# A change to a kernel

A Trainium2 kernel in raw Bass. Each change is traced through the code before it is run; then its result is given, and at the end why.

## The inputs

The reference program's inputs, by name, type and shape:

~~~text
x: float32 [100000, 64]
src: int32 [25000]
dst: int32 [25000]
edge_attr_64: float32 [25000, 64]
L0_gnn_gate_w: float32 [128, 1]
L0_gnn_gate_b: float32 [1]
L1_gnn_W1: float32 [64, 128]
L1_gnn_as1: float32 [2, 64]
L1_gnn_ad1: float32 [2, 64]
L1_gnn_b1: float32 [128]
L1_gnn_W2: float32 [128, 128]
L1_gnn_as2: float32 [2, 64]
L1_gnn_ad2: float32 [2, 64]
L1_gnn_b2: float32 [64]
L2_gnn_beta: float32 [1]
L3_gnn_Wl: float32 [64, 64]
L3_gnn_bl: float32 [64]
L3_gnn_Wn: float32 [64, 64]
L3_gnn_bn: float32 [64]
~~~

## The kernel

This version passes the check below. Parts that the changes do not touch are left out, as marked.

~~~python
from contextlib import ExitStack
import concourse.bass as bass
from concourse import mybir
F32 = mybir.dt.float32
I32 = mybir.dt.int32
BF16 = mybir.dt.bfloat16
ALU = mybir.AluOpType
ACT = mybir.ActivationFunctionType
AX = mybir.AxisListType.X
NODES, EDGES, D, H = 100000, 25000, 64, 2
P = 125
NJ = NODES // P
ROWS = EDGES + NODES
J = EDGES // P
NC = 8
# ... lines 16 to 18 left out
U = 2
# ... lines 20 to 22 left out
W1ROW, W2ROW = D + 5, 2 * D + 4
NW = W2ROW + 4 + D
# ... lines 25 to 39 left out
    before = chain.n if chain else 0
# ... lines 41 to 66 left out
    before = chain.n if chain else 0
# ... lines 68 to 75 left out
            assert chain.n == per
    if chain:
        chain.base, chain.n = 0, total + (pairs_n - 3) * per
    body(pairs_n, False, True, True)
    body(pairs_n + 1, False, False, True)
def build(nc, x, src, dst, edge_attr, gate_w, gate_b, W1, as1, ad1, b1, W2, as2, ad2, b2, beta, Wl, bl, Wn, bn, out):
    ctx = ExitStack()
    with ctx:
        def sb(name, shape, dt=F32):
            return ctx.enter_context(nc.sbuf_tensor(name, shape, dt))
        def sem(name):
            return ctx.enter_context(nc.semaphore(name))
        def sems(names):
            return [sem(n) for n in names.split()]
        ident = sb("ident", [128, 128])
        eps = sb("eps", [128, 1])
        eps8 = sb("eps8", [128, 1])
        w1_dup = sb("w1_dup", [128, 128])
        w1_t = sb("w1_t", [128, D])
        w1_t_diag = sb("w1_t_diag", [128, 128])
        w2_ext = sb("w2_ext", [128, 132])
# ... lines 97 to 112 stand in the diff
        att_tmp = sb("att_tmp", [128, 4, D])
        wn_diag = sb("wn_diag", [128, 128])
        wl_diag = sb("wl_diag", [128, 128])
# ... lines 116 to 122 stand in the diff
        bn_row = sb("bn_row", [1, D])
        bn_all = sb("bn_all", [P, D])
        bl_row = sb("bl_row", [1, D])
        gw = sb("gw", [P, 2, D])
        gb = sb("gb", [P, 1])
        beta_all = sb("beta_all", [P, 1])
        banks = ctx.enter_context(nc.psum_tensor("banks", [128, 8, 512], F32))
        bank = [banks[:, i, :] for i in range(8)]
        s_v, s_g = sems("s_v s_g")
        v = Chain(nc.vector, s_v)
        pool = Chain(nc.gpsimd, s_g)
        X1 = nc.dram_tensor("x1_rows", [ROWS, W1ROW], F32).ap()
        H2 = nc.dram_tensor("h2_rows", [ROWS, W2ROW], F32).ap()
        X2 = nc.dram_tensor("x2_rows", [ROWS, D], F32).ap()
        X3 = nc.dram_tensor("x3_rows", [ROWS, D], F32).ap()
        NORM = nc.dram_tensor("norm_rows", [NODES, 2], F32).ap()
        PLACES = nc.dram_tensor("edge_places", [2, EDGES], I32).ap()
        ED = nc.dram_tensor("x1_mixed_edge_rows", [EDGES, 2 * D], F32).ap()
        EP = nc.dram_tensor("edge_projections", [EDGES, D], F32).ap()
        SORTED = nc.dram_tensor("sorted_pairs", [2, SORT], I32).ap()
        def plane(name, dt=F32):
            return sb(name, [P, J], dt)
        def plane_all(name, dt=F32):
            t = sb(name, [PALL, J], dt)
            return t[0:PALL, :], t[0:P, :]
        A = sb("edge_rows", [PALL, J * (W1ROW + D)])
        def rows_of(at, width, parts=P):
            return A[0:parts, at:at + J * width].rearrange("p (j w) -> p j w", w=width)
        src_i_all, src_i = plane_all("src_i", I32)
        dst_i_all, dst_i = plane_all("dst_i", I32)
        scat_i_all, scat_i = plane_all("scat_i", I32)
        src_scat_i_all, src_scat_i = plane_all("src_scat_i", I32)
        key_i_all, key_i = plane_all("key_i", I32)
        dst_place_i_all, dst_place_i = plane_all("dst_place_i", I32)
        norm_d = plane("norm_d")
        norm_s_all, norm_s = plane_all("norm_s")
        src_place_i_all, src_place_i = norm_s_all.bitcast(I32), norm_s.bitcast(I32)
        col_i_all, col_i = src_i_all, src_i
        xs_all, xd_all = rows_of(0, D, PALL), rows_of(J * D, D, PALL)
        xs, xd = rows_of(0, D), rows_of(J * D, D)
        own4 = sb("own4", [P, J, 4])
# ... lines 164 to 170 stand in the diff
        def gather(g, to, table, idx, done, cols=range(J)):
            for j in cols:
                g.indirect_dma_start(out=to[:, j, :], out_offset=None, in_=table,
                                     in_offset=bass.IndirectOffsetOnAxis(ap=idx[:, j:j + 1], axis=0)).then_inc(done, 16)
        dens_selfs = sb("dens_selfs", [P, 4 * J])
        dens = [dens_selfs[:, h * J:h * J + J] for h in range(2)]
        selfs = [dens_selfs[:, (2 + h) * J:(3 + h) * J] for h in range(2)]
        bounds = {}
        def last_row(g, rows):
            if rows not in bounds:
                bounds[rows] = g.to_reg(rows - 1)
            return bounds[rows]
        def scatter(g, table, frm, idx, cols, done):
            for j in range(cols):
                g.indirect_dma_start(out=table, out_offset=bass.IndirectOffsetOnAxis(ap=idx[:, j:j + 1], axis=0),
                                     in_=frm[:, j, :] if len(frm.shape) == 3 else frm[:, j:j + 1], in_offset=None,
                                     bounds_check=last_row(g, table.shape[0]), oob_is_err=False).then_inc(done, 16)
        ALL = 16 * J
        s_ends, s_gx = sems("s_ends s_gx")
        s_made, s_const, s_w, s_wd, s_w1sb, s_mixp, s_pads = sems("s_made s_const s_w s_wd s_w1sb s_mixp s_pads")
        loads = [
            (w1_dup[0:D, :], W1), (w1_dup[D:128, :], W1),
            (w2_ext[:, 0:128], W2), (out_w[0:D, :], Wn),
            (att1[:, 0:2, :], as1.unsqueeze(0).to_broadcast([128, H, D])),
            (att1[:, 2:4, :], ad1.unsqueeze(0).to_broadcast([128, H, D])),
            (att2[:, 0:2, :], as2.unsqueeze(0).to_broadcast([128, H, D])),
            (att2[:, 2:4, :], ad2.unsqueeze(0).to_broadcast([128, H, D])),
            (b1_col[:, :], b1.unsqueeze(1)), (b2_row[:, :], b2.unsqueeze(0)), (bn_row[:, :], bn.unsqueeze(0)),
            (bn_all[:, :], bn.unsqueeze(0).to_broadcast([P, D])),
            (bl_row[:, :], bl.unsqueeze(0)),
            (gw[:, :, :], gate_w.rearrange("(s f) o -> o s f", s=2).to_broadcast([P, 2, D])),
            (gb[:, :], gate_b.unsqueeze(0).to_broadcast([P, 1])),
            (beta_all[:, :], beta.unsqueeze(0).to_broadcast([P, 1])),
        ]
        with nc.Block() as block:
            @block.sync
            def _(sp):
                sp.wait_ge(s_pads, 1)
                sp.dma_start(src_i[:, :], edges_of(src)).then_inc(s_ends, 16)
                sp.dma_start(dst_i[:, :], edges_of(dst)).then_inc(s_ends, 16)
                for to, frm in loads:
                    sp.dma_start(to, frm).then_inc(s_w, 16)
                sp.wait_ge(s_made, 1)
                for h in range(2):
                    half = slice(h * D, h * D + D)
# ... lines 216 to 230 stand in the diff
                pool.link(g.affine_select(out=ident[:, :], in_=ident[:, :], compare_op=ALU.not_equal, fill=1.0,
                                          base=0, pattern=[[-1, 128]], channel_multiplier=1))
                g.memset(eps[:, :], EPS)
                g.memset(eps8[:, :], 1e-8).then_inc(s_const, 1)
                g.wait_ge(s_ends, 2 * 16)
                gather(g, xs_all, x, src_i_all, s_gx, range(START[0]))
            @block.vector
            def _(dve):
                for t in (src_i_all, dst_i_all, key_i_all, src_place_i_all):
                    done = dve.memset(t, 0)
                done.then_inc(s_pads, 1)
                for t in (scat_i_all, src_scat_i_all):
# ... lines 243 to 249 stand in the diff
                def centre(rows, m):
                    v.link(dve.tensor_reduce(row_mean[0:rows, :], m, AX, ALU.add))
                    v.link(dve.tensor_scalar(row_mean[0:rows, :], row_mean[0:rows, :], 1.0 / D, None, ALU.mult))
                    v.link(dve.tensor_scalar(m, m, row_mean[0:rows, :], None, ALU.subtract))
                for k in range(4):
                    part = slice((k % H) * D, (k % H) * D + D)
                    v.link(dve.tensor_tensor(att_tmp[:, k, :], w1_dup[:, part], att1[:, k, :], ALU.mult))
                v.link(dve.tensor_reduce(wa[:, :], att_tmp[:, :, :], AX, ALU.add))
                for h in range(2):
                    half = slice(h * D, h * D + D)
                    dve.tensor_copy(wa_pair[half, 4 * h:4 * h + 4], wa[half, :])
                for k in range(4):
                    part = slice((k % H) * D, (k % H) * D + D)
                    v.link(dve.tensor_tensor(att_tmp[:, k, :], w2_ext[:, part], att2[:, k, :], ALU.mult))
                v.link(dve.tensor_reduce(w2_ext[:, 128:132], att_tmp[:, :, :], AX, ALU.add))
                for h in range(H):
                    centre(128, w2_ext[:, h * D:h * D + D])
                v.link(dve.tensor_tensor(w2_mean[:, :], w2_ext[:, 0:D], w2_ext[:, D:128], ALU.add))
                v.link(dve.tensor_scalar(w2_mean[:, :], w2_mean[:, :], 0.5, None, ALU.mult))
                dve.wait_ge(s_mixp, 1)
                v.link(dve.tensor_copy(w1_t[:, :], bank[0][:, 0:D]))
                for h in range(H):
                    half = slice(h * D, h * D + D)
                    done = dve.tensor_copy(w1_t_diag[half, half], w1_t[half, :])
                done.then_inc(s_w1sb, 1)
                dve.wait_ge(s_mixp, 2)
                y_cols = slice(W2ROW + 4, NW)
                v.link(dve.tensor_copy(heads_w[:, :], bank[3][:, 0:W2ROW]))
                v.link(dve.tensor_copy(node_w[0:D, 0:W2ROW], bank[1][0:D, 0:W2ROW]))
                v.link(dve.tensor_copy(node_w[0:D, W2ROW:W2ROW + 4], wa[0:D, :]))
                v.link(dve.tensor_tensor(node_w[0:D, y_cols], bank[1][0:D, W2ROW:W2ROW + D], ident[0:D, 0:D], ALU.add))
                centre(D, node_w[0:D, y_cols])
                v.link(dve.tensor_tensor(out_w[0:D, :], out_w[0:D, :], ident[0:D, 0:D], ALU.add))
                centre(D, out_w[0:D, :])
                v.link(dve.memset(bias_row[:, :], 0.0))
                v.link(dve.tensor_copy(bias_row[:, 0:W2ROW], bank[2][0:1, 0:W2ROW]))
                centre(1, b2_row[:, :])
                for cols in (slice(0, D), slice(D, 2 * D)):
                    v.link(dve.tensor_tensor(bias_row[:, cols], bias_row[:, cols], b2_row[:, :], ALU.add))
                v.link(dve.tensor_tensor(bias_row[:, y_cols], bank[2][0:1, W2ROW:W2ROW + D], b2_row[:, :], ALU.add))
# ... lines 290 to 303 stand in the diff
            def _(pe):
                pe.wait_ge(s_w, 16 * len(loads))
                pe.wait_ge(s_const, 1)
                pe.transpose(bank[0][:, 0:D], w1_dup[0:D, :], ident[0:D, 0:D]).then_inc(s_mixp, 1)
                pe.wait_ge(s_w1sb, 1)
                pe.matmul(bank[3][:, 0:W2ROW], w1_t_diag[:, :], w2_ext[:, :], start=True, stop=True)
                for rows, w in ((bank[1][0:D, :], w1_t[:, :]), (bank[2][0:1, :], b1_col[:, :])):
                    pe.matmul(rows[:, 0:W2ROW], w, w2_ext[:, :], start=True, stop=True)
                    done = pe.matmul(rows[:, W2ROW:W2ROW + D], w, w2_mean[:, :], start=True, stop=True)
                done.then_inc(s_mixp, 1)
        def rowbuf(name, width, n=U):
            return [sb(f"{name}{u}", [P, NC, width]) for u in range(n)]
        def rowbuf_all(name, width):
            pair = [sb(f"{name}{u}", [PALL, NC, width]) for u in range(U)]
            return pair, [t[0:P] for t in pair]
        n_in, n_c, n_sq = rowbuf("n_in", D), rowbuf("n_c", D), rowbuf("n_sq", D)
        n_out_all, n_out = rowbuf_all("n_out", D)
        r_h2 = rowbuf("r_h2", W2ROW)
        r_x2_all, r_x2 = rowbuf_all("r_x2", D)
        r_x3, r_x3_all = r_x2, r_x2_all
        n_t = [sb(f"n_t{u}", [128, NC // 2 * P]) for u in range(U)]
# ... lines 325 to 327 left out
        e_dup = [sb(f"e_dup{u}", [P, NC, 2, D]) for u in range(U)]
        NCH = NJ // NC
        def phase(name, names, double=""):
            made = {n: sem(f"s_{name}_{n}") for n in names.split()}
            made.update({n: [sem(f"s_{name}_{n}{u}") for u in range(U)] for n in double.split()})
            return type(name, (), made)
        def flat(t):
            return t.rearrange("p c f -> p (c f)")
        def wide(t, width=D):
            return t.unsqueeze(2).to_broadcast([P, t.shape[1], width])
        def cols3(t):
            return t.rearrange("p (c f) -> p c f", f=D)
        def is_first(i):
            return isinstance(i, int) and i == 0
        def is_at(i, n):
            return isinstance(i, int) and i == n
        def h2_slot(c):
            return bank[4 + c // 3][0:P, c % 3 * W2ROW:c % 3 * W2ROW + W2ROW]
        def rows_dma(sp, to, frm, done):
            for part in (slice(0, SPLIT), slice(SPLIT, P)):
                sp.dma_start(to[part, :], frm[part, :]).then_inc(done, 16)
# ... lines 349 to 366 stand in the diff
            def store(i):
                for u in range(U):
                    sp.wait_ge(sn.terms, 4 * i + 2 * u + 2)
                    rows_dma(sp, node_rows(X1[EDGES:ROWS], i, u, W1ROW), flat(r_x1[u][:, :, :]), sn.x1_out[u])
                    sp.wait_ge(sn.row, 4 * i + 2 * u + 2)
                    rows_dma(sp, node_rows(H2[EDGES:ROWS], i, u, W2ROW), flat(r_h2[u][:, :, :]), sn.h2_out[u])
            def store_x2(i):
                for u in range(U):
                    sp.wait_ge(sn.x2, 2 * i + u + 1)
                    rows_dma(sp, node_rows(X2[EDGES:ROWS], i, u, D), flat(r_x2[u][:, :, :]), sn.x2_out[u])
            def load_next(i):
                for u in range(U):
                    sp.wait_ge(sn.centred, 2 * i + u + 1)
                    load(i + 1, u)
            for u in range(U):
                load(0, u)
            load_next(0)
            load_next(1)
            with nc.sync.Fori(2, NPAIRS - 1) as i:
                store(i - 2)
                load_next(i)
# ... lines 388 to 394 left out
        def nodes_dve(dve):
            def body(i, a, b, c):
# ... lines 397 to 401 left out
                if c:
                    for u in range(U):
                        if not is_at(i, 2):
                            dve.wait_ge(sn.x1_out[u], ROWS_DONE * k)
                        dve.tensor_copy(r_x1[u][:, :, 0:D], x1_in[u][:, :, 0:D]).then_inc(sn.x1_rows, 1)
                if b:
                    for u in range(U):
# ... lines 409 to 413 left out
                        dve.tensor_tensor(x1_in[u][:, :, 0:D], n_c[u][:, :, :], wide(n_r[u][:, :]), ALU.mult).then_inc(sn.x1, 1)
# ... lines 415 to 432 left out
        def nodes_act(act):
            def body(i, a, b, c):
# ... lines 435 to 439 left out
                for u in range(U):
                    if c:
                        act.wait_ge(sn.x1_rows, 2 * k + u + 1)
                        for h in range(2):
                            act.wait_ge(sn.product, 4 * k + 2 * u + h + 1)
                            y = product[h][:, :, :, W2ROW + 4:NW]
                            nc.scalar.copy(half(r_x1[u][:, :, D + 1:W1ROW], h), product[h][:, :, :, W2ROW:W2ROW + 4]).then_inc(sn.terms, 1)
# ... lines 447 to 449 left out
                                act.wait_ge(sn.h2_out[u], ROWS_DONE * k)
                            nc.scalar.copy(half(e_dup[u][:, :, 0, :], h), y)
                            nc.scalar.copy(half(r_h2[u][:, :, :], h), product[h][:, :, :, 0:W2ROW]).then_inc(sn.row, 1)
                    if b:
                        act.wait_ge(sn.turned, 2 * j + u + 1)
                        transposed_act(u).then_inc(sn.turned_sb, 1)
                if a:
                    for u in range(U):
                        act.wait_ge(sn.centred, 2 * i + u + 1)
                        nc.scalar.activation(flat(n_sq[u][:, :, :]), flat(n_c[u][:, :, :]), ACT.Square, scale=D ** -0.5).then_inc(sn.squares, 1)
                if c:
                    for u in range(U):
                        act.wait_ge(sn.var2, 2 * k + u + 1)
                        nc.scalar.activation(n_sd2[u][:, :], n_var2[u][:, :], ACT.Sqrt, bias=eps[0:P, :]).then_inc(sn.dev2, 1)
            skewed3(nc.scalar, NPAIRS, body)
        def nodes_pe(pe):
            def body(i, a, b, c):
                j, k = i - 1, i - 2
                for u in range(U):
                    if c:
                        pe.wait_ge(sn.turned_sb, 2 * k + u + 1)
# ... lines 471 to 479 stand in the diff
                        transposed_rows(pe, x1_in[u], u).then_inc(sn.turned, 1)
            skewed3(nc.tensor, NPAIRS, body)
        assert ROWS // P // NC % 2
        sx3 = phase("x3", "squares var dev x3", "loaded stored")
        X3CH = ROWS // P // NC
        def x3_sp(sp):
            def load(i, u):
                rows_dma(sp, flat(r_x2[u][:, :, :]), node_rows(X2, i, u, D), sx3.loaded[u])
            def store(i, u):
                rows_dma(sp, node_rows(X3, i, u, D), flat(n_out[u][:, :, :]), sx3.stored[u])
            for u in range(U):
                load(0, u)
            with nc.sync.Fori(1, X3CH // 2) as i:
                for u in range(U):
                    sp.wait_ge(sx3.x3, 2 * i - 1 + u)
                    load(i, u)
                    store(i - 1, u)
            for u in range(U):
                sp.wait_ge(sx3.x3, X3CH - 2 + u)
                if u < X3CH % 2:
# ... lines 500 to 518 left out
        def x3_act(act):
            def body(i, us):
                for u in us:
                    act.wait_ge(sx3.loaded[u], ROWS_DONE * i + ROWS_DONE)
                    nc.scalar.activation(flat(n_sq[u][:, :, :]), flat(r_x2[u][:, :, :]), ACT.Square, scale=D ** -0.5).then_inc(sx3.squares, 1)
# ... lines 524 to 531 left out
        def out_load(sp, i, q):
            for u in range(U):
                if not is_first(i) and not is_at(i, 1):
                    sp.wait_ge(so.turned, 2 * i - 3 + u)
                rows_dma(sp, flat(o_in[q][u][:, :, :]), node_rows(X3[EDGES:ROWS], i, u, D), so_loaded[q][u])
        def out_store(sp, i, q):
            for u in range(U):
                sp.wait_ge(so.row, 2 * i + u + 1)
                rows_dma(sp, node_rows(out, i, u, D), flat(o_out[q][u][:, :, :]), so_stored[q][u])
# ... lines 541 to 551 left out
        def out_pe(pe):
            def body(i, q, a, b):
                if b:
                    for u in range(U):
# ... lines 556 to 559 left out
                        for c in range(NC // 2):
                            done = pe.matmul(y_bank(1 - q, u)[:, c * 128:(c + 1) * 128], n_t[u][:, c * P:(c + 1) * P], wn_pair[:, :],
                                             start=False, stop=c == NC // 2 - 1)
                        done.then_inc(so.y, 1)
                if a:
                    for u in range(U):
                        pe.wait_ge(so_loaded[q][u], ROWS_DONE // 2 * (i - q) + ROWS_DONE)
                        for c in range(NC // 2):
                            done = pe.transpose(bank[5 + u][:, c * P:(c + 1) * P], flat(o_in[q][u][:, 2 * c:2 * c + 2, :]), ident[0:P, 0:P])
                        done.then_inc(so.turned, 1)
            skewed_by_two(nc.tensor, NPAIRS, body)
        def out_act(act):
            def body(i, q, a, b):
                if b:
                    for u in range(U):
                        act.wait_ge(so.y, 2 * i - 1 + u)
                        nc.scalar.activation(flat(n_sq[u][:, :, :]), y_bank(1 - q, u), ACT.Square, scale=D ** -0.5).then_inc(so.squares, 1)
                        if not is_at(i, 1) and not is_at(i, 2):
                            act.wait_ge(so.row, 2 * i - 5 + u)
                        nc.scalar.copy(e_dup[u][:, :, 1 - q, :], cols3(y_bank(1 - q, u))).then_inc(so.copied, 1)
                if a:
                    for u in range(U):
                        act.wait_ge(so.turned, 2 * i + u + 1)
                        nc.scalar.copy(n_t[u][:, :], bank[5 + u][:, 0:NC // 2 * P]).then_inc(so.turned_sb, 1)
# ... lines 584 to 588 left out
        def out_dve(dve, start, end):
            def body(k, q, first):
                at = 4 * k + 2 * q + 1
                for u in range(U):
                    dve.wait_ge(so.squares, at + u)
                    dve.tensor_reduce(n_var[u][:, :], n_sq[u][:, :, :], AX, ALU.add).then_inc(so.var, 1)
                for u in range(U):
                    dve.wait_ge(so.dev, at + u)
# ... lines 597 to 599 left out
                    dve.wait_ge(so.copied, at + u)
# ... lines 601 to 632 left out
        def tall(row):
            return row[:, :].unsqueeze(1).to_broadcast([P, NC, D])
# ... lines 635 to 650 left out
        def transpose_pe(pe, frm, rows, cols):
            crossings["pe"] += 1
            pe.wait_ge(s_tin, crossings["pe"])
            pe.transpose(crossings["bank"][0:cols, 0:rows], frm, ident[0:rows, 0:rows]).then_inc(s_tout, 1)
        def segments_dve(dve):
# ... lines 656 to 662 left out
            transpose_dve(dve, dve.tensor_copy(cross_in[0:P, :], reach_f[:, J - 1:J].to_broadcast([P, 128])))
            v.link(dve.tensor_copy(pass_f_t[:, :], crossings["bank"][:, 0:P]))
            dve.tensor_scalar(pen_f_t[:, :], pass_f_t[:, :], 1.0, -LOW, ALU.subtract, ALU.mult)
            transpose_dve(dve, dve.tensor_copy(cross_in[0:P, :], reach_r[:, 0:1].to_broadcast([P, 128])))
            v.link(dve.tensor_copy(pass_r_t[:, :], crossings["bank"][:, 0:P]))
# ... lines 668 to 674 left out
                transpose_dve(dve, dve.tensor_tensor_scan(crossed[0:n, P - 1::-1], pass_r_t[0:n, ::-1], crossings["bank"][0:n, P - 1::-1], 0.0, ALU.mult, ALU.add))
# ... lines 676 to 681 left out
            v.link(dve.tensor_copy(to, crossings["bank"][0:P, 0:n]))
# ... lines 683 to 685 left out
        def over_segments(dve, kind, ws):
# ... lines 687 to 699 left out
            at, n = 0 if kind == "hold" else J - 1, len(ws)
            for k, w in enumerate(ws):
                done = dve.tensor_copy(ends[:, k:k + 1], w[:, at:at + 1])
            v.link(done)
            carry_dve(dve, ends[:, 0:n], n, kind, carry_in[:, 0:n])
            for k, w in enumerate(ws):
# ... lines 706 to 713 left out
        def scan_rows_dve(dve, rows, features):
            for f in features:
                done = dve.tensor_tensor_scan(rows[:, :, f], cont[:, :], rows[:, :, f], 0.0, ALU.mult, ALU.add)
            v.link(done)
        def sum_rows_dve(dve, rows, carry):
            for f in range(D):
                done = dve.tensor_tensor_scan(rows[:, :, f], cont[:, :], rows[:, :, f], 0.0, ALU.mult, ALU.add)
                if f % SCANS_BETWEEN == SCANS_BETWEEN - 1:
                    v.link(done)
            carry_dve(dve, rows[:, J - 1, :], D, "sum", carry[:, :])
# ... lines 724 to 726 left out
        def repeat_act(to, factors, done=None):
            ins = nc.scalar.copy(to[:, :, 1:SW], factors.unsqueeze(1).to_broadcast([P, FPS, NC]))
# ... lines 729 to 737 left out
        def add_carry(dve, to, rows, carry, i, u, tmp):
            v.link(dve.tensor_tensor(tmp, wide(chunk(reach_f, i, u)), tall(carry), ALU.mult))
            v.link(dve.tensor_tensor(to, chunk(rows, i, u), tmp, ALU.add))
# ... lines 741 to 763 left out
        def sort_sp(sp):
            sp.wait_ge(s_sfill, 1)
            for to, frm in ((ki_srt, PLACES[0]), (di_srt, PLACES[1])):
                sp.dma_start(to[0:FULL, :], frm[0:FULL * SF].rearrange("(p f) -> p f", f=SF)).then_inc(s_sorting, 16)
                sp.dma_start(to[FULL:FULL + 1, 0:EDGES - FULL * SF], frm[FULL * SF:EDGES].unsqueeze(0)).then_inc(s_sorting, 16)
        def sort_store_sp(sp):
            sp.wait_ge(s_sorted, 1)
            for n, frm in enumerate((ki_srt, di_srt)):
                sp.dma_start(SORTED[n].rearrange("(p f) -> p f", f=SF), frm[:, :]).then_inc(s_sorting, 16)
# ... lines 773 to 821 left out
        def sort_pe(pe, part):
            now = 0
            for what, _ in STEPS[part[0]:part[1]]:
                if what == "turn":
                    crossings["pe"] += 1
                    pe.wait_ge(s_tin, crossings["pe"])
                    for h in range(SF // 128):
                        part = slice(h * 128, h * 128 + 128)
                        ins = pe.transpose(bank[0][:, part], k_srt[now][:, part], ident[:, :])
# ... lines 831 to 835 left out
        def load_order(sp, keys, done):
            sp.dma_start(key_i[:, :], edges_of(keys)).then_inc(done, 16)
            sp.dma_start(prev_i[1:P, :], keys[J - 1:EDGES - 1].rearrange("(p j) -> p j", j=J)).then_inc(done, 16)
            sp.dma_start(prev_i[0:1, 1:J], keys[0:J - 1].unsqueeze(0)).then_inc(done, 16)
            sp.dma_start(next_i[0:P - 1, :], keys[1:EDGES - J + 1].rearrange("(p j) -> p j", j=J)).then_inc(done, 16)
            sp.dma_start(next_i[P - 1:P, 0:J - 1], keys[EDGES - J + 1:EDGES].unsqueeze(0)).then_inc(done, 16)
        def order_dve(dve):
            segments_dve(dve)
        def first_ends(dve, place, tmp, at):
            v.link(dve.tensor_tensor(first_end[:, :], reach_f[:, :], last[:, :], ALU.mult))
            v.link(dve.tensor_tensor(tmp, first_end[:, :], place, ALU.mult))
            dve.tensor_reduce(at[:, 0:1], tmp, AX, ALU.add)
            v.link(dve.tensor_reduce(at[:, 1:2], first_end[:, :], AX, ALU.add))
            dve.tensor_copy(first_i[:, :], at[:, 0:1])
            v.link(dve.tensor_scalar(at[:, 1:2], at[:, 1:2], 1.0, -float(FAR), ALU.subtract, ALU.mult))
            v.link(dve.tensor_tensor(at[:, 1:2], at[:, 0:1], at[:, 1:2], ALU.add))
            dve.tensor_copy(first_scat_i[:, :], at[:, 1:2])
# ... lines 853 to 904 left out
        def edge_rows(t, i, u, width):
            return t.rearrange("(p j) f -> p (j f)", p=P)[:, bass.ds((2 * i + u) * NC * width, NC * width)]
# ... lines 907 to 918 left out
        def deviation_act(act, s, i, us, r=0, rounds=1, frm=None):
            for u in us:
                if frm is None:
                    act.wait_ge(s.centred, s.done_turns + turn(i, 1, 0, u, us))
                nc.scalar.activation(flat(n_sq[u][:, :, :]), flat(n_c[u][:, :, :]) if frm is None else frm(u), ACT.Square,
# ... lines 924 to 927 left out
        def transpose_pairs(pe, frm, to):
            for c in range(NC // 2):
                done = pe.transpose(to[:, c * P:(c + 1) * P], flat(frm[:, 2 * c:2 * c + 2, :]), ident[0:P, 0:P])
            return done
        def product_pairs(pe, u, w, to, alone=True):
# ... lines 933 to 935 left out
        def scatter_pass(s, parts):
            def program(g):
                def body(i, us):
                    for rows_ready, table, rows, idx, done in parts:
                        for u in us:
                            g.wait_ge(rows_ready, turn(i, 1, 0, u, us))
                            scatter(g, table, rows[u], idx[:, (2 * i + u) * NC:(2 * i + u + 1) * NC], NC, done[u])
# ... lines 943 to 949 left out
        p_in, p_out = ([flat(t[:, :, :])[:, k * NC * D:(k + 1) * NC * D] for t in r_h2] for k in range(2))
        p_t = [both_x_t[:, u * (NC // 2 * P):(u + 1) * (NC // 2 * P)] for u in range(U)]
# ... lines 952 to 969 left out
        def project_pe(pe):
            def product(i):
# ... lines 972 to 976 left out
                for c in range(NC // 2):
                    done = pe.matmul(bank[6 + u][0:P, c * 128:(c + 1) * 128], p_t[u][:, c * P:(c + 1) * P], wl_diag[:, :], start=False, stop=c == NC // 2 - 1)
                done.then_inc(sp_.y, 1)
            for i in range(ECH):
# ... lines 981 to 984 left out
                for c in range(NC // 2):
                    done = pe.transpose(bank[4 + u][:, c * P:(c + 1) * P], p_in[u][:, c * 128:(c + 1) * 128], ident[0:P, 0:P])
                done.then_inc(sp_.turned, 1)
                if i:
                    product(i - 1)
            product(ECH - 1)
        def project_act(act):
            def row(i):
# ... lines 993 to 995 left out
                nc.scalar.copy(p_out[i % 2], bank[6 + i % 2][0:P, :]).then_inc(sp_.row, 1)
            for i in range(ECH):
                act.wait_ge(sp_.turned, i + 1)
                nc.scalar.copy(p_t[i % 2], bank[4 + i % 2][:, 0:NC // 2 * P]).then_inc(sp_.turned_sb, 1)
# ... lines 1000 to 1004 left out
        def gather_groups(g, to, table, idx):
            for n, (start, end) in enumerate(groups):
# ... lines 1007 to 1012 left out
        fetched = flat(r_x2[0][:, :, :])[:, 0:W1ROW]
        at = 2 * (NC // 2 * P)
        gate_sums = both_x_t[0:P, at:at + D * SW].rearrange("p (f c) -> p f c", c=SW)
        gate_cont = [both_x_t[0:P, at + D * SW + u * FPS * SW:at + D * SW + (u + 1) * FPS * SW].rearrange("p (f c) -> p f c", c=SW) for u in range(U)]
        crossings["bank"] = bank[7]
        with nc.Block() as block:
# ... lines 1019 to 1034 left out
            def _(sp):
                nodes_sp(sp)
                sp.wait_ge(s_places, 4)
                for n, places in enumerate((src_place_i, dst_place_i)):
# ... lines 1039 to 1042 left out
                for i in range(ECH):
                    sp.wait_ge(s0.row, i + 1)
                    rows_dma(sp, edge_rows(X1[0:EDGES], i // 2, i % 2, W1ROW), flat(r_x1[i % 2][:, :, :]), s0.stored[i % 2])
                projected(sp)
            @block.vector
            def _(dve):
# ... lines 1049 to 1057 left out
                def dots(rows, k, to, chunks):
                    for at in range(chunks[0], chunks[1], 2):
                        some = range(at, min(at + 2, chunks[1]))
                        for i in some:
                            done = dve.tensor_tensor(e_dup[i % 2][:, :, 1, :], rows[:, i * NC:i * NC + NC, :],
                                                     gw[:, k, :].unsqueeze(1).to_broadcast([P, NC, D]), ALU.mult)
# ... lines 1064 to 1067 left out
                def step(i):
                    if i < ECH:
                        c, t = slice(i * NC, i * NC + NC), ring[i % 4]
# ... lines 1071 to 1093 left out
                for n, (start, end) in enumerate(groups):
                    a, b = start * NC, end * NC
                    c = slice(a, b)
# ... lines 1097 to 1131 left out
            def _(act):
# ... lines 1133 to 1135 left out
                def step(i):
                    if i < ECH:
# ... lines 1138 to 1141 left out
                        nc.scalar.activation(flat(n_sq[i % 2][:, :, :]), flat(ring[i % 4][:, :, :]), ACT.Square, scale=D ** -0.5).then_inc(s0.squares, 1)
# ... lines 1143 to 1146 left out
                    if 2 <= i <= ECH + 1:
# ... lines 1148 to 1153 left out
                        nc.scalar.copy(r_x1[k % 2][:, :, 0:D], n_out[k % 2][:, :, :])
                        act.wait_ge(s0.turned, k + 1)
                        nc.scalar.copy(n_t[k % 2][:, :], bank[k % 2][:, 0:NC // 2 * P]).then_inc(s0.turned_sb, 1)
                    if i >= 3:
# ... lines 1158 to 1160 left out
                        nc.scalar.copy(own4[:, m * NC:m * NC + NC, :], terms)
                        nc.scalar.copy(r_x1[m % 2][:, :, D + 1:W1ROW], terms).then_inc(s0.row, 1)
                for n, (start, end) in enumerate(groups):
                    c = slice(start * NC, end * NC)
# ... lines 1165 to 1173 left out
                nc.scalar.copy(n_t[1][:, 0:P], bank[0][:, 0:P]).then_inc(s0.turned_sb, 1)
                act.wait_ge(s0.terms, ECH + 1)
                nc.scalar.copy(first_x1[:, D + 1:W1ROW], bank[2][0:P, 0:4]).then_inc(s0.row, 1)
            @block.tensor
            def _(pe):
                nodes_pe(pe)
                project_pe(pe)
                def products(i):
# ... lines 1182 to 1185 left out
                    for c in range(NC // 2):
                        done = pe.matmul(bank[2 + u][0:P, 8 * c:8 * c + 8], n_t[u][:, c * P:c * P + P], wa_pair[:, :], start=True, stop=True)
# ... lines 1188 to 1196 left out
                pe.transpose(bank[0][:, 0:P], flat(n_out[0][:, 0:2, :]), ident[0:P, 0:P]).then_inc(s0.turned, 1)
                pe.wait_ge(s0.turned_sb, ECH + 1)
                pe.wait_ge(s0.row, ECH)
                pe.matmul(bank[2][0:P, 0:8], n_t[1][:, 0:P], wa_pair[:, :], start=True, stop=True).then_inc(s0.terms, 1)
# ... lines 1201 to 1205 left out
        GPSIMD_COLS, VECTOR_COLS = slice(0, SHARE), slice(SHARE, J)
        s_shared = sem("s_shared")
        def weigh3(eng, chain, at):
            return eng.tensor_tensor(xc[:, at, :], xc[:, at, :], wide(heads[0][:, at]), ALU.mult)
# ... lines 1210 to 1214 left out
        all_sums = both_x_t[0:P, 0:H * D * SW].rearrange("p (h f c) -> p h f c", h=H, c=SW)
        sums = [all_sums[:, h] for h in range(H)]
        all_factors = both_x_t[0:P, H * D * SW:H * D * SW + U * H * FPS * SW].rearrange("p (k f c) -> p k f c", f=FPS, c=SW)
        factors = [[all_factors[:, H * u + h] for h in range(H)] for u in range(U)]
        LAST = NC * (groups[-1][1] - groups[-1][0])
        pass_scaled = w1_t_diag[:, 0:P]
# ... lines 1221 to 1235 left out
        def running_softmax(dve, s, rows, at, n):
            a, b = (NC * c for c in groups[n])
            c, w = slice(a, b), b - a
# ... lines 1239 to 1242 left out
            for h in range(H):
                done = dve.tensor_tensor(run[:, 2 + h, 0:w], rows[:, c, at + h], dens[h][:, c], ALU.add)
# ... lines 1245 to 1269 left out
        def merge_own(dve, s, n, share):
            a, b = (NC * c for c in groups[n])
            c, w = slice(a, b), b - a
# ... lines 1273 to 1291 left out
        def sum_chunk(dve, s, i, start, rows_of_head):
            c, w = slice(i * NC, i * NC + NC), slice((i - start) * NC, (i - start) * NC + NC)
# ... lines 1294 to 1300 left out
        def factors_act(act, s, i, start):
            if i >= 2:
                act.wait_ge(s.x, i - 1)
            w = slice((i - start) * NC, (i - start) * NC + NC)
# ... lines 1305 to 1319 left out
        def ends_in(dve, s):
# ... lines 1321 to 1330 left out
            for h in range(H):
                transpose_dve(dve, dve.tensor_copy(cross_in[0:P, 0:D + 1], end_exp[:, h:h + 1].to_broadcast([P, D + 1])))
                dve.tensor_copy(pass_scaled[0:D + 1, :], crossings["bank"][0:D + 1, 0:P])
# ... lines 1334 to 1336 left out
                transpose_dve(dve, dve.tensor_tensor_scan(crossed[0:D + 1, 1:P + 1], pass_scaled[0:D + 1, :], crossings["bank"][0:D + 1, 0:P], 0.0, ALU.mult, ALU.add))
                dve.tensor_copy(mass_in[:, h:h + 1], crossings["bank"][0:P, D:D + 1])
                v.link(dve.tensor_copy(carry_rows[h][:, :], crossings["bank"][0:P, 0:D]))
# ... lines 1340 to 1358 left out
        with nc.Block() as block:
# ... lines 1360 to 1374 left out
            def _(dve):
# ... lines 1376 to 1379 left out
                for n, (start, end) in enumerate(groups):
# ... lines 1381 to 1383 left out
                    for i in range(start, end):
                        u, w = i % 2, slice((i - start) * NC, (i - start) * NC + NC)
# ... lines 1386 to 1410 left out
            def _(pe):
                over_segments_pe(pe, "hold", 2)
                sort_pe(pe, PARTS[1])
                def turn_chunk(i):
# ... lines 1415 to 1418 left out
                    for c in range(NC):
                        done = pe.transpose(bank[2 * u + c // 4][:, c % 4 * P:(c % 4 + 1) * P], e_dup[u][:, c, :, :].rearrange("p h f -> p (h f)"), ident[0:P, 0:P])
                    done.then_inc(s1.turned, 1)
                def heads_chunk(i):
# ... lines 1423 to 1426 left out
                    for c in range(NC):
                        if c % 3 == 0:
                            cols = min(3, NC - c) * W2ROW
# ... lines 1430 to 1442 left out
                pe.transpose(bank[0][:, 0:P], first_mixed.rearrange("p h f -> p (h f)"), ident[0:P, 0:P]).then_inc(s1.turned, 1)
                pe.wait_ge(s1.turned_sb, ECH + 1)
                pe.wait_ge(s1.row, ECH)
                add_bias(pe, bank[4][0:P, 0:W2ROW], h2_bias[:, 0:W2ROW])
                pe.matmul(bank[4][0:P, 0:W2ROW], turned_pair[0][0][:, 0:P], heads_w[:, :], start=False, stop=True).then_inc(s1.h2, 1)
            @block.scalar
            def _(act):
                def own_chunk(i):
# ... lines 1451 to 1455 left out
                    for c in range(NC):
                        at = i * NC + c
                        for h in range(H):
                            done = nc.scalar.activation(e_dup[u][:, c, h, :], r_x1[u][:, c, 0:D], ACT.Copy, scale=tops[h][:, at:at + 1])
                    done.then_inc(s1.own, 1)
                def turned_chunk(i):
                    act.wait_ge(s1.turned, i + 1)
                    for b in range(2):
                        done = nc.scalar.copy(turned_pair[i % 2][b], bank[2 * (i % 2) + b][:, 0:NC // 2 * P])
                    done.then_inc(s1.turned_sb, 1)
                def row_chunk(i):
# ... lines 1467 to 1470 left out
                    for b, cols in enumerate((3, 3, 2)):
                        at = bank[4 + b][0:P, 0:cols * W2ROW]
                        nc.scalar.copy(own4[:, i * NC + 3 * b:i * NC + 3 * b + cols, :], at.rearrange("p (c w) -> p c w", w=W2ROW)[:, :, 2 * D:W2ROW])
                        done = nc.scalar.copy(flat(r_h2[u][:, 3 * b:3 * b + cols, :]), at)
                    done.then_inc(s1.row, 1)
                for n, (start, end) in enumerate(groups):
# ... lines 1477 to 1497 left out
                nc.scalar.copy(turned_pair[0][0][:, 0:P], bank[0][:, 0:P]).then_inc(s1.turned_sb, 1)
                act.wait_ge(s1.h2, ECH + 1)
                act.wait_ge(s1.stored[1], ROWS_DONE * (ECH // 2))
                nc.scalar.copy(first_row, bank[4][0:P, 0:W2ROW]).then_inc(s1.row, 1)
            @block.sync
            def _(sp):
                def load(i):
                    rows_dma(sp, flat(r_x1[i % 2][:, :, :]), edge_rows(X1[0:EDGES], i // 2, i % 2, W1ROW), s1.loaded[i % 2])
                for i in range(U):
                    load(i)
                def store_heads(i):
                    sp.wait_ge(s1.row, i + 1)
                    rows_dma(sp, edge_rows(H2[0:EDGES], i // 2, i % 2, W2ROW), flat(r_h2[i % 2][:, :, :]), s1.stored[i % 2])
                for i in range(ECH):
                    u = i % 2
                    sp.wait_ge(s1.x, i + 1)
                    rows_dma(sp, edge_rows(ED, i // 2, u, 2 * D), flat(e_dup[u][:, :, :, :].rearrange("p c h f -> p c (h f)")), s1.mixed[u])
# ... lines 1515 to 1522 left out
        ha = rows_of(0, W2ROW)
        fetched_parts, fetched_h2, fetched_x1 = flat(n_out[0][:, :, :])[:, 0:2 * D], r_h2[0][:, 0, :], r_x1[1][:, 0, :]
        first_own, first_y, first_x2 = small[:, 31:33], n_out[1][:, 0:4, :], r_x2[1][:, 0, :]
        with nc.Block() as block:
            @block.gpsimd
            def _(g):
                gather_groups(g, rows_of(0, W2ROW, PALL), H2, src_place_i_all)
# ... lines 1530 to 1542 left out
            def _(dve):
# ... lines 1544 to 1548 left out
                def step(i, start):
                    u = i % 2
                    if i < ECH:
                        w = slice((i - start) * NC, (i - start) * NC + NC)
# ... lines 1553 to 1570 left out
                for n, (start, end) in enumerate(groups):
# ... lines 1572 to 1598 left out
            def _(pe):
                over_segments_pe(pe, "hold", 2)
                sort_pe(pe, PARTS[2])
                for i in range(ECH):
# ... lines 1603 to 1608 left out
                    for k, term in enumerate(terms):
                        done = pe.matmul(cols3(bank[1 + i % 4][0:P, :]), ident[0:P, 0:P], term, start=k == 0, stop=k == len(terms) - 1)
# ... lines 1611 to 1613 left out
            def _(act):
                def own_chunk(i):
# ... lines 1616 to 1619 left out
                    for c in range(NC):
                        at = i * NC + c
                        for h, to in enumerate((n_in[u], n_c[u])):
                            done = nc.scalar.activation(to[:, c, :], r_h2[u][:, c, h * D:h * D + D], ACT.Copy, scale=tops[h][:, at:at + 1])
                    done.then_inc(s2.own, 1)
                def norm_chunk(i):
                    if i < ECH:
                        act.wait_ge(s2.y, i + 1)
                        nc.scalar.activation(flat(n_sq[i % 2][:, :, :]), bank[1 + i % 4][0:P, :], ACT.Square, scale=D ** -0.5).then_inc(s2.squares, 1)
# ... lines 1629 to 1631 left out
                for n, (start, end) in enumerate(groups):
# ... lines 1633 to 1650 left out
            def _(sp):
                def load(i):
                    u = i % 2
                    rows_dma(sp, flat(r_x1[u][:, :, :]), edge_rows(X1[0:EDGES], i // 2, u, W1ROW), s2.loaded[u])
                    rows_dma(sp, flat(r_h2[u][:, :, :]), edge_rows(H2[0:EDGES], i // 2, u, W2ROW), s2.loaded[u])
                def store(i):
                    sp.wait_ge(s2.row, i + 1)
                    rows_dma(sp, edge_rows(X2[0:EDGES], i // 2, i % 2, D), flat(r_x2[i % 2][:, :, :]), s2.stored[i % 2])
# ... lines 1659 to 1661 left out
                for i in range(ECH):
                    u = i % 2
                    sp.wait_ge(s2.x, i + 1)
                    rows_dma(sp, edge_rows(ED, i // 2, u, 2 * D), flat(e_dup[u][:, :, :, :].rearrange("p c h f -> p c (h f)")), s2.mixed[u])
# ... lines 1666 to 1678 left out
        with nc.Block() as block:
# ... lines 1680 to 1686 left out
            def _(g):
                g.wait_ge(s_ordered, ORDER_DONE[1])
                for n, (start, end) in enumerate(groups):
# ... lines 1690 to 1692 left out
                for n, (start, end) in enumerate(groups):
# ... lines 1694 to 1699 left out
            def _(dve):
# ... lines 1701 to 1706 left out
                for n, (start, end) in enumerate(groups):
# ... lines 1708 to 1762 left out
        def edges_dma(sp, to, table, n, done):
            rows = table[0:EDGES].rearrange("(p j) f -> p j f", p=P)
            cols = slice(groups[n][0] * NC, groups[n][1] * NC)
            for part in (slice(0, SPLIT), slice(SPLIT, P)):
                sp.dma_start(to[part, cols, :], rows[part, cols, :]).then_inc(done, 16)
        with nc.Block() as block:
            @block.sync
            def _(sp):
# ... lines 1771 to 1780 left out
                for n, (start, end) in enumerate(zip(starts, starts[1:])):
# ... lines 1782 to 1797 left out
            def _(dve):
# ... lines 1799 to 1802 left out
                def message(n):
                    cols = slice(groups[n][0] * NC, groups[n][1] * NC)
# ... lines 1805 to 1808 left out
                for n, (start, end) in enumerate(zip((0, *OUT_CUTS), OUT_CUTS)):
# ... lines 1810 to 1851 left out
            def _(act):
                out_act(act)
                def body(i, us):
                    for u in us:
                        act.wait_ge(s4.sum_turned, turn(i, 1, 0, u, us))
                        nc.scalar.copy(n_t[u][:, :], bank[4 + u][:, 0:NC // 2 * P]).then_inc(s4.sum_turned_sb, 1)
# ... lines 1858 to 1875 left out
~~~

## The check

Each version is built for the chip and then run in the instruction-level simulator with its race detector on. The run must end, and the outputs must be finite and agree with the reference within bounds. A version can fail by a data race, a semaphore race, a deadlock, NaN or inf, wrong values, a read of memory that it has not written, or a refusal by the build. The simulator fills memory that was never written with NaN and refuses most reads of bytes that still belong to an earlier tile. The race detector takes semaphore waits and drains, with what follows from them, as order. Queue order serves between TensorE's matmuls and transposes, except in the row-tile case below; on another engine it does not order a compute instruction's write after an earlier compute instruction's read, whatever the distance. It also counts as data races, when nothing orders them, two engines on one PSUM bank and 32-partition quadrant, reads included; two matmuls from different row tiles of one tiling mode into one bank and quadrant; and two Pool instructions in which different Q7 cores both read or both write the same 16 partitions, the cores being counted from each operand's start partition. A wait on an engine's compute instruction covers its earlier compute instructions. Most reads of SBUF or PSUM bytes last written under another tensor's name are refused, padding included.

## Change 1, to the kernel above

~~~diff
--- before.py
+++ after.py
@@ -97,16 +97,18 @@
         w2_mean = sb("w2_mean", [128, D])
         heads_w = sb("heads_w", [128, W2ROW])
         wa = sb("wa", [128, 4])
-        node_w = sb("node_w", [D + 1, NW])
+        node_w = sb("node_w", [128, NW])
         out_w = sb("out_w", [D, D])
         wn_pair = sb("wn_pair", [128, 128])
         wn_bias = sb("wn_bias", [3, NC * D], BF16)
         wl_bias = sb("wl_bias", [3, NC * D], BF16)
         h2_bias = sb("h2_bias", [3, 3 * W2ROW], BF16)
         ones3 = sb("ones3", [3, 128], BF16)
-        bias_parts = [sb(f"bias_parts{n}", [1, 3, w], BF16) for n, w in enumerate((D, D, W2ROW))]
-        piece = sb("bias_part", [1, W2ROW], BF16)
-        rest = sb("bias_rest", [1, W2ROW])
+        bias_parts = [sb(f"bias_parts{n}", [1, 3, w], BF16) for n, w in enumerate((D, D, NW))]
+        node_bias = sb("node_bias", [128, 2 * NW], BF16)
+        ones_pair = sb("ones_pair", [128, P], BF16)
+        piece = sb("bias_part", [1, NW], BF16)
+        rest = sb("bias_rest", [1, NW])
         wa_pair = sb("wa_pair", [128, 8])
         att1 = sb("att1", [128, 4, D])
         att2 = sb("att2", [128, 4, D])
@@ -116,7 +118,7 @@
         bias_row = sb("bias_row", [1, NW])
         r_x1 = [sb(f"r_x1{u}", [P, NC, W1ROW]) for u in range(U)]
         both_x_t = sb("x_t", [128, U * NC * P])
-        x_t = [both_x_t[0:D + 1, u * NC * P:(u + 1) * NC * P] for u in range(U)]
+        x_t = [both_x_t[:, u * NC // 2 * P:(u + 1) * NC // 2 * P] for u in range(U)]
         row_mean = sb("row_mean", [128, 1])
         b1_col = sb("b1_col", [128, 1])
         b2_row = sb("b2_row", [1, D])
@@ -164,7 +166,7 @@
         fill = A[0:P, J * D:J * D + 2 * NJ].rearrange("p (j a) -> p j a", a=2)
         norm_place_all = A[:, 2 * J * D + NC * (D + 1):2 * J * D + NC * (D + 1) + 2 * J].rearrange("p (j a) -> p j a", a=2)
         norm_place = norm_place_all[0:P, :, :]
-        x1_in = [t[:, 0:NC * (D + 1)].rearrange("p (c f) -> p c f", f=D + 1)
+        x1_in = [t[:, 0:NC * D].rearrange("p (c f) -> p c f", f=D)
                  for t in (own4[:, :, :].rearrange("p j a -> p (j a)"), A[0:P, 2 * J * D:])]
         def edges_of(t):
             return t.rearrange("(p j) -> p j", p=P)
@@ -216,15 +218,19 @@
                     sp.dma_start(wl_diag[half, half], Wl).then_inc(s_wd, 16)
                     sp.dma_start(wn_diag[half, half], Wn).then_inc(s_wd, 16)
                 sp.wait_ge(s_made, 2)
-                sp.dma_start(node_w[D:D + 1, :], bias_row[:, :]).then_inc(s_wd, 16)
+                sp.dma_start(node_w[D:2 * D, :], node_w[0:D, :]).then_inc(s_wd, 16)
+                for h in range(2):
+                    for k in range(3):
+                        sp.dma_start(node_bias[h * D + k:h * D + k + 1, :].rearrange("o (c f) -> o c f", f=NW),
+                                     bias_parts[2][:, k].unsqueeze(1).to_broadcast([1, 2, NW])).then_inc(s_wd, 16)
                 for h in range(2):
                     half = slice(h * D, h * D + D)
                     sp.dma_start(wn_pair[half, half], out_w[:, :]).then_inc(s_wd, 16)
                 for to, frm, times, width in ((wn_bias, bias_parts[0], NC, D), (wl_bias, bias_parts[1], NC, D), (h2_bias, bias_parts[2], 3, W2ROW)):
                     for k in range(3):
                         sp.dma_start(to[k:k + 1, :].rearrange("o (c f) -> o c f", f=width),
-                                     frm[:, k].unsqueeze(1).to_broadcast([1, times, width])).then_inc(s_wd, 16)
-                sp.wait_ge(s_wd, (4 + 1 + 2 + 9) * 16)
+                                     frm[:, k, 0:width].unsqueeze(1).to_broadcast([1, times, width])).then_inc(s_wd, 16)
+                sp.wait_ge(s_wd, (4 + 1 + 6 + 2 + 9) * 16)
             @block.gpsimd
             def _(g):
                 pool.link(g.memset(ident[:, :], 0.0))
@@ -243,7 +249,8 @@
                     dve.memset(t, FAR)
                 dve.memset(norm_place_all, 0.0)
                 dve.memset(dst_place_i_all, 0)
-                for t in (w1_t_diag, wl_diag, wa_pair, wn_pair):
+                dve.memset(ones_pair[:, :], 1.0)
+                for t in (node_bias, w1_t_diag, wl_diag, wa_pair, wn_pair):
                     dve.memset(t[:, :], 0.0)
                 dve.memset(wn_diag[:, :], 0.0).then_inc(s_made, 1)
                 dve.wait_ge(s_w, 16 * len(loads))
@@ -290,14 +297,13 @@
                 centre(1, bias_row[:, y_cols])
                 centre(1, bn_row[:, :])
                 v.link(dve.memset(ones3[:, :], 1.0))
-                for row, to, w in ((bn_row, bias_parts[0], D), (bl_row, bias_parts[1], D), (bias_row, bias_parts[2], W2ROW)):
+                for row, to, w in ((bn_row, bias_parts[0], D), (bl_row, bias_parts[1], D), (bias_row, bias_parts[2], NW)):
                     v.link(dve.tensor_copy(rest[:, 0:w], row[:, 0:w]))
                     for k in range(3):
                         v.link(dve.tensor_copy(piece[:, 0:w], rest[:, 0:w]))
                         v.link(dve.tensor_copy(to[:, k], piece[:, 0:w]))
                         v.link(dve.tensor_tensor(rest[:, 0:w], rest[:, 0:w], piece[:, 0:w], ALU.subtract))
                 for u in range(U):
-                    dve.memset(x1_in[u][:, :, D:D + 1], 1.0)
                     done = dve.memset(r_x1[u][:, :, D:D + 1], 1.0)
                 done.then_inc(s_made, 1)
             @block.tensor
@@ -349,18 +355,18 @@
         def node_rows(t, i, u, width):
             return t.rearrange("(p j) f -> p (j f)", p=P)[:, bass.ds((2 * i + u) * NC * width, NC * width)]
         def transposed_rows(pe, rows, u):
-            for c in range(NC):
-                done = pe.transpose(bank[4 + 2 * u + c // 4][0:D + 1, c % 4 * P:c % 4 * P + P], rows[:, c, :], ident[0:P, 0:P])
+            for c in range(NC // 2):
+                done = pe.transpose(bank[4 + u][:, c * P:(c + 1) * P], flat(rows[:, 2 * c:2 * c + 2, :]), ident[0:P, 0:P])
             return done
         def transposed_act(u):
-            return nc.scalar.copy(x_t[u][:, :].rearrange("f (b n) -> f b n", b=2), banks[0:D + 1, 4 + 2 * u:6 + 2 * u, 0:NC // 2 * P])
+            return nc.scalar.copy(x_t[u], bank[4 + u][:, 0:NC // 2 * P])
         def add_bias(pe, to, bias):
             pe.matmul(to, ones3[:, 0:P], bias, start=True, stop=False)
         sn = phase("node", "centred squares squares2 var var2 dev dev2 x1 turned turned_sb x1_rows product terms row x2", "loaded x1_out h2_out x2_out")
         product = [banks[0:P, 2 * h:2 * h + 2, 0:2 * NW].rearrange("p b (c w) -> p b c w", w=NW) for h in range(2)]
         NPAIRS = NCH // 2
         def half(t, h):
-            return t[:, h * NC // 2:(h + 1) * NC // 2, :].rearrange("p (b c) w -> p b c w", c=2)
+            return t[:, h * NC // 2:(h + 1) * NC // 2, :].rearrange("p (c b) w -> p b c w", b=2)
         def nodes_sp(sp):
             def load(i, u):
                 rows_dma(sp, flat(n_in[u][:, :, :]), node_rows(x, i, u, D), sn.loaded[u])
@@ -471,9 +477,13 @@
                         for h in range(2):
                             if u or not is_at(i, 2):
                                 pe.wait_ge(sn.row, 4 * k - 1 + 2 * u + h)
-                            for n in range(NC // 2):
-                                at = (h * NC // 2 + n) * P
-                                done = pe.matmul(product[h][:, n // 2, n % 2, :], x_t[u][:, at:at + P], node_w[:, :], start=True, stop=True)
+                            for b in range(2):
+                                pe.matmul(bank[2 * h + b][0:P, 0:2 * NW], ones_pair[b * D:b * D + D, :], node_bias[b * D:b * D + D, :], start=True, stop=False)
+                            for n in range(2):
+                                at = (2 * h + n) * P
+                                for b in range(2):
+                                    rows = slice(b * D, b * D + D)
+                                    done = pe.matmul(product[h][:, b, n, :], x_t[u][rows, at:at + P], node_w[rows, :], start=False, stop=n == 1)
                             done.then_inc(sn.product, 1)
                     if b:
                         pe.wait_ge(sn.x1, 2 * j + u + 1)
~~~

### Trace

1. Hunks in order.
- Allocations: `node_w` grows to 128 partitions, `bias_parts[2]`, `piece` and `rest` to NW wide; `node_bias` [128, 2*NW] and `ones_pair` [128, P] are new, both BF16.
- `x_t[u]`: 128 partitions by 500 columns instead of D+1 by 1000.
- `x1_in`: rows of D instead of D+1.
- Sync, first block: a copy of `node_w` into rows 64 to 127, six DMAs into `node_bias`, a `0:width` slice, a new `s_wd` total.
- Vector: memsets of `ones_pair` and `node_bias`, the bias split at width NW, the ones column of `x1_in` dropped.
- `transposed_rows`, `transposed_act`: four paired transposes into `bank[4 + u]`, one copy out.
- `half`: chunk order (c b) instead of (b c).
- `nodes_pe`: bias matmul per bank, then K=64 products on rows 0:64 and 64:128.

2. Sizes. W1ROW = 69, W2ROW = 132, NW = 200. The two-row bias covers 400 fp32, inside a 512-fp32 bank. The four transposes fill 4*125 = 500 columns. `x_t` slices: u=0 gives 0:500; u=1 gives 8//2*125 = 500 to 16//2*125 = 1000. SBUF grows by 800 (node_bias) + 250 (ones_pair) + 408 + 136 + 272 bytes, near 1.9 KB a partition. `node_w` stays at 800 bytes, since space is reserved on all partitions. The total cannot be formed with allocations left out.

3. Is every byte of `node_w` written before the copy? Vector writes columns 0:132, 132:136 from `wa`, and 136:200 from `bank[1]` plus `ident`, then centres them. The increment to `s_made` 2 comes later on the same queue and the wait covers earlier instructions. Sync waits `s_made` 2 before `node_w[D:2 * D, :]` is loaded from `node_w[0:D, :]`. Rows 0:64 are only read by the DMA and rows 64:128 have no other writer.

4. `node_bias`. Its memset precedes `wn_diag`'s, which raises `s_made` to 1, so the DMAs behind `s_made` 2 land on finished zeros. Rows written: 0, 1, 2, 64, 65, 66, all distinct. Destination is [1, 2, 200]; source `bias_parts[2][:, k]` is [1, 200], unsqueezed and broadcast to [1, 2, 200]. Both are BF16, so the Sync queue performs no cast, which the Trainium skill's DMA page reserves for GpSimd. The source was filled by `v.link` copies before `s_made` 2.

5. Do bias columns 132:200 hold proper values? `bias_row` is memset to 0, 0:132 gets `bank[2]`, 0:128 also `b2_row`, the y columns are written and centred; 132:136 stay zero. The split now runs at w = 200 with `piece` and `rest` of 200: in range. For D rows, `to[:, k]` is still [1, 64]. `frm[:, k, 0:width]` for `h2_bias` gives 132. The three-part bf16 split holds about 24 bits, so the bias loses nothing that matters.

6. Count on `s_wd`: two halves times two = 4; 1 copy; 2*3 = 6; 2 for `wn_pair`; 3*3 = 9. That is 22, and the wait is (4+1+6+2+9)*16. Only the full total is waited on, and the node phase follows in a later Block.

7. `x1_in` layout. `own4` has 800 floats a partition and 512 are used. The view in A takes 2*J*D to +512, while `norm_place_all` starts at +520: no overlap. Vector writes `[:, :, 0:D]`, all of each row, so a transpose of `flat(rows[:, 2 * c:2 * c + 2, :])` reads only written data. The dropped ones column was the bias row of the old product, which the new bias matmul replaces.

8. Row order. Transpose c puts row 2c on partitions 0:64 and row 2c+1 on 64:128, at columns c*125. In the product, h, n, b read pair 2h+n, half b, so row 4h+2n+b goes to `product[h][:, b, n, :]`. `half(t, h)` takes rows 4h to 4h+3 as (c b), so [b, c] is row 4h+2c+b. Check h=1, n=0, b=1: pair 2, row 5; half gives 4+0+1 = 5. They agree. The ACT outputs have three free dims, as the product input has; all printed readers of `product` go through `half`. Lines 415 to 432 and 447 to 449 are unseen.

9. Row tiles. Operands at partitions 0 and 64 with K=64 are two row tiles of one mode. The PSUM page of the Trainium skill warns of different row tiles writing one bank. Bias b writes `bank[2 * h + b]`; products for b write `product[h][:, b, n, :]`, the same bank 2h+b. h=0: tile 0 has bank 0, tile 64 bank 1; h=1: banks 2 and 3. No bank sees both. lhsT and rhs share start partitions each time (`ones_pair`/`node_bias`, `x_t`/`node_w`), as the tile position demands.

10. Accumulation. The bias matmul with start=True clears the bits of the bank's quadrants and writes columns 0:400. The n=0 product (0:200) and n=1 product (200:400) add with start=False, each once. Zero rows 3:63 of `node_bias` add nothing; the three part rows give the bias once. Bf16 bias then fp32 products target fp32 PSUM. Order within a bank is one row tile's queue order.

11. Reuse of product banks. ACT's row count after (k,u,h) is 4k+2u+h+1; the previous use of `product[h]` is two earlier, 4k-1+2u+h, exactly the wait. It precedes the new bias matmuls. First trip k=0,u=0 has no earlier user; k=0,u=1,h=0 waits 1; k=49,u=1,h=1 waits 198. `sn.product` rises on the last matmul (b=1, n=1); does that cover the b=0 tile? A wait covers the engine's earlier ones, and the tensor page says matmuls complete in program order across tiles.

12. Transposes. At i=1, j=0 fills banks 4 and 5 with no prior reader. At i=2, u=0, PE waits `turned_sb` 1 (k=0), runs its products, then writes bank 4 again; ACT's copy of bank 4 is finished. ACT overwrites `x_t[0]` only after `sn.turned` 3, behind those products on PE. Last k=49 waits 99 and 100, so both copies are done before `project_pe` writes banks 4 and 5. ACT writes `p_t`, now the same bytes as `x_t`, only after `sp_.turned`, behind all node matmuls.

13. Lost initial writes? Columns 1000:2000 of `both_x_t` are no longer written by the node phase, though `gate_sums` lives there. The old writes reached only partitions 0:64 while the later views span 0:124, so a passing version could not lean on them for 65:124. Banks 6 and 7 lose old writes on 65 partitions likewise; `bank[7]` for crossings is written by a transpose over the region it reads.

14. Forecast: no fault found on the printed lines. The riskiest new access is the pair of 64-row tiles running side by side; it is closed by `product[h][:, b, n, :]` with `bank[2 * h + b]`, which gives each row tile its own bank. Residual risk lies in unseen readers of `product` and in space for about 1.9 KB.

Verdict before the run: it passes the check (chance of passing: 84 in 100).

### Result

The version deadlocked.

~~~text
DeadlockException: Deadlock detected!
simulate(): machine quiescent with 17 timeline(s) still parked — deadlock:
  The program has branches, so an instruction said to be still to come may never run.
  Core 0: PE is stuck at I-5093 (Matmult, kernel.py:359): s_node_x1 (Sem118) is 100 and must be >= 101. Everything found on this core that adds to it has run; DVE I-3132 (TensorTensor, kernel.py:420) is the last in program order.
  Core 0: DVE is stuck at I-3156 (TensorReduce, kernel.py:430): s_node_squares2 (Sem113) is 198 and must be >= 200
~~~

## Trying a fix

PE waits for `s_node_x1` 101, yet 50 pairs with `U = 2` raise it only to 100. The transpose wait `2 * j + u + 1` gives 101 at j=50, u=0, so at i=51. That call is `body(pairs_n + 1, False, False, True)`, whose second flag should skip the transposes. The change's `for b in range(2)` in `nodes_pe` rebinds that flag `b`, leaving it 1 after the u=0 products. `if b:` then holds, and PE parks before the k=49, u=1 products. DVE's 198 against 200 is likely the consequence: two squares per buffer, the last buffer's missing. Earlier calls with c true had b true anyway. A repair must leave the flag alone: both new loops need another name, here at the rebinding itself. No other printed loop of the change rebinds a flag.

~~~diff
--- before.py
+++ after.py
@@ -478,11 +478,11 @@
                             if u or not is_at(i, 2):
                                 pe.wait_ge(sn.row, 4 * k - 1 + 2 * u + h)
-                            for b in range(2):
-                                pe.matmul(bank[2 * h + b][0:P, 0:2 * NW], ones_pair[b * D:b * D + D, :], node_bias[b * D:b * D + D, :], start=True, stop=False)
+                            for s in range(2):
+                                pe.matmul(bank[2 * h + s][0:P, 0:2 * NW], ones_pair[s * D:s * D + D, :], node_bias[s * D:s * D + D, :], start=True, stop=False)
                             for n in range(2):
                                 at = (2 * h + n) * P
-                                for b in range(2):
-                                    rows = slice(b * D, b * D + D)
-                                    done = pe.matmul(product[h][:, b, n, :], x_t[u][rows, at:at + P], node_w[rows, :], start=False, stop=n == 1)
+                                for s in range(2):
+                                    rows = slice(s * D, s * D + D)
+                                    done = pe.matmul(product[h][:, s, n, :], x_t[u][rows, at:at + P], node_w[rows, :], start=False, stop=n == 1)
                             done.then_inc(sn.product, 1)
                     if b:
~~~

With `s` as the loop name, `b` stays False at i=51, so PE goes from the u=0 products straight to those of u=1, and the last x1 wait is 100. Operands, banks and counts are unchanged, and no space is added. The run stopped at the end of the node phase, so the values and everything after it remain untested; steps 8 to 12 support the pairing, the row tiles and the bank handover. Left-out readers are the remaining risk. Chance of passing: 90 in 100.

The patched version passed the check.

The run confirms the renaming: the check passes, values included, though the patched version was not run on a chip. It cures the fault, since with `b` left False the drain trip no longer emits the wait or the transposes behind it. No order is added, and neither an overlap nor a part of the change is given up. "Earlier calls with c true had b true anyway" is partly a guess, since most of that helper's calls are left out.

## Why change 1 failed

The deciding rule is Python scoping: a `for` target inside a function rebinds a parameter of the same name for the rest of that call, and the flag is read after the loop. Before the change no loop around the products used a flag's name; theirs were `u`, `h` and `n`. A chip would hang too, since the debugging page of the Trainium skill names unsatisfiable semaphore waits as a cause of hangs.

The trace in hindsight. Step 12 went wrong. Steps 11 and 12 both reached the last trip, k = 49, but computed only the `sn.row` and `turned_sb` waits ("Last k=49 waits 99 and 100"); those numbers are right. Step 12 went on to "so both copies are done before `project_pe`", assuming that PE leaves the node phase. Neither evaluated `if b:` on that trip. Steps 8 and 9 used `b` as a plain half index without setting it beside the parameter of `body(i, a, b, c)`.

The signature, the new loops, the flag test after them and the last drain call were all printed, so the fault could be found by reading. Steps 8 to 10 on mapping, banks and accumulation agree with the code, and the patched version, which keeps them, passed. Step 14 ranked row tiles as the main risk and overlooked the flag.

To carry over. When a change adds a Python loop inside a function, compare its variable with the function's parameters and with every name read after the loop begins. In a stage body of a software pipeline, then evaluate every flag on the fill and drain trips, where the flags differ from the steady ones.
